# WKV recurrence, then two rounds of top-k workspace attention

A Trainium2 kernel in raw Bass, and a series of changes to it. Each change is traced through the code, then its result is given.

The first block walks 32 tiles: the sync engine streams `kT` and `xT` into rotating buffers, the scalar engine takes exponentials and logarithms, Pool caps and multiplies, and the vector engine does further elementwise work. The tensor engine sums numerator and denominator in PSUM with identity and diagonal matmuls, and transposes each result tile so that it can be stored in natural row order. `head(t)` gathers the four selected rows per slot by indirect DMA (for the first pair the block before it has already issued the gather and, for t = 1, weighted the rows), weights them into `Xb` and projects them into workspace keys and values, one pair of batches at a time. `tail(t)` then runs the attention over 32 tiles, with residual and normalisation; the first tail also forms the logits for the second round. Within a block, order between engines comes from explicit semaphore counts, and PSUM tiles that share a bank are kept apart by these counts too.

## The inputs

The reference program's inputs, by name, type and shape:

~~~text
x: float32 [4, 1024, 1024]
fside_BxSxS_0: float32 [4, 1024, 1024]
cond_512: float32 [4, 256]
L0_cond_w: float32 [1024]
L0_cond_u: float32 [1024]
L0_ffn_workspace: float32 [16, 1024]
L0_ffn_compete_w: float32 [16, 1024]
L0_ffn_compete_b: float32 [16]
L0_ffn_write_w: float32 [1024, 1024]
L0_ffn_write_b: float32 [1024]
L0_ffn_in_proj_w: float32 [3072, 1024]
L0_ffn_in_proj_b: float32 [3072]
L0_ffn_out_proj_w: float32 [1024, 1024]
L0_ffn_out_proj_b: float32 [1024]
L0_ffn_ig_w: float32 [1, 1024]
L0_ffn_ig_b: float32 [1]
L0_ffn_norm_pre_w: float32 [1024]
L0_ffn_norm_post_w: float32 [1024]
~~~

## The kernel

This version passes the check below. Parts that the changes do not touch are left out, as marked.

~~~python
import concourse.bass as bass
from concourse import mybir
from contextlib import ExitStack
fp32 = mybir.dt.float32
bf16 = mybir.dt.bfloat16
ALU = mybir.AluOpType
ACT = mybir.ActivationFunctionType
AXX = mybir.AxisListType.X
AXXY = mybir.AxisListType.XY
P = 128
B, T, C = 4, 1024, 1024
TD = 256
S, K = 16, 4
H = C // 64
NC = C // P
NT = B * NC
BS = B * S
HS = H * S
HP = H // 2
Q = 4
TQ = T // Q
EXP_MAX = 30.0
EXP_CAP = 10686474581524.463
ER_CAP = 2.0 ** 62
BIG = 3.0e38
SCALE = 0.125
def wait(eng, sem, count):
    if not (isinstance(count, int) and count <= 0):
        eng.wait_ge(sem, count)
# ... lines 30 to 40 left out
def build(nc, xT, kT, x, cond, w_cols, u_cols, work_t, cw_cols, npre_cols, npost_cols, cb_col, wr_T, wr_b, wq, wk_T,
          wv_T, bq_cols, bk_cols, bv_cols, wo_T, wo_b, npost, out):
    with ExitStack() as ctx:
        def sb(name, shape, dt=fp32):
            return ctx.enter_context(nc.sbuf_tensor(name, shape, dt))
        def sem(name):
            return ctx.enter_context(nc.semaphore(name))
        x0T_d = nc.dram_tensor("x0T_scratch", [NT, P, T], fp32).ap()
        x1T_d = nc.dram_tensor("x1T_scratch", [NT, P, C], fp32).ap()
        sb_d = nc.dram_tensor("score_bias_scratch", [B, HP, 32], fp32).ap()
        xn_d = [nc.dram_tensor(f"x{t}_natural_scratch", [2 * B * T, C // 2], fp32).ap() for t in range(2)]
# ... lines 52 to 83 left out
        AM, BM = cut(20480, 8192), cut(28672, 8192)
# ... lines 85 to 102 left out
        banks = [ctx.enter_context(nc.psum_tensor(f"bank{i}", [P, 2 * 512], fp32)) for i in range(4)]
# ... lines 104 to 116 left out
        def csem(name):
            cond_sems.append(cond_ctx.enter_context(nc.semaphore(name)))
            return cond_sems[-1]
# ... lines 120 to 123 left out
        def constants_sp(sp):
# ... lines 125 to 132 left out
            for n in (1, 2):
                sp.dma_start(rbuf[n], xT[n, :, :]).then_inc(r_in[n], 16)
        def constants_pool(pool):
            nc.gpsimd.memset(ident[:], 0.0).then_inc(c_id, 1)
            nc.gpsimd.memset(fold[:], 0.0).then_inc(c_id, 1)
            nc.gpsimd.memset(Xb[:], 0.0).then_inc(c_id, 1)
            pool.wait_ge(c_id, 3)
            nc.gpsimd.affine_select(out=ident[:], in_=ident[:], compare_op=ALU.not_equal, fill=1.0, base=0,
                                    pattern=[[-1, P]], channel_multiplier=1).then_inc(c_id, 1)
            for q in range(Q):
                nc.gpsimd.affine_select(out=fold[:], in_=fold[:], compare_op=ALU.not_equal, fill=1.0,
                                        base=-32 * q, pattern=[[0, 2], [-1, S]], channel_multiplier=1).then_inc(c_id, 1)
                pool.wait_ge(c_id, 5 + q)
        def constants_dve(dve):
            n = [0]
# ... lines 148 to 174 left out
        def head_constants_dve(dve):
            dve.wait_ge(c_id, 4)
            for q in range(B):
                nc.vector.memset(base[32 * q:32 * q + 32, 1:2], 2.0 * T * q + 0.25).then_inc(hc_base, 1)
# ... lines 179 to 190 left out
        def constants_act(act):
            act.wait_ge(cin, 10 * 16)
            nc.scalar.activation(wcol[:], wcol[:], ACT.Exp).then_inc(c_act, 1)
            act.wait_ge(c_act, 1)
            nc.scalar.activation(wcol[:], wcol[:], ACT.Exp, scale=-1.0).then_inc(c_act, 1)
            act.wait_ge(kc_ok, 1)
            nc.scalar.activation(ek[0], ek[0], ACT.Exp).then_inc(ek_ok, 1)
            act.wait_ge(c_dve, 6)
            nc.scalar.activation(small[:, 4:8], small[:, 0:4], ACT.Exp, scale=-1.0).then_inc(c_act, 1)
        HT = T // 2
        ev, od = slice(0, HT), slice(HT, T)
# ... lines 202 to 225 left out
        def pair_rows(pr):
            return slice(64 * pr, 64 * pr + 64)
# ... lines 228 to 230 left out
        def top_index(dve, t, pr, logit):
# ... lines 232 to 235 left out
            for rows, to in ((slice(0, 64), slice(0, 64)),) if pr == 0 else \
                    ((slice(64, 96), slice(0, 32)), (slice(96, P), slice(32, 64))):
                nc.vector.tensor_scalar(gidx[pr][to, :], idx8[rows, 0:K], 2.0, base[rows, 0:1], ALU.mult, ALU.add)\
                    .then_inc(idx_ok, 1)
            nc.vector.tensor_scalar(top8[h, 8:12], top8[h, 0:4], cbcol[h, :], None, ALU.add).then_inc(sel_ok, 1)
            dve.wait_ge(sel_ok, 4 * t + 2 * pr + 1)
            nc.vector.tensor_scalar(top8[h, 12:13], top8[h, 8:9], -1.0, None, ALU.mult).then_inc(sel_ok, 1)
        def top_exp(act, t, pr):
            h = pair_rows(pr)
            act.wait_ge(sel_ok, 4 * t + 2 * pr + 2)
            nc.scalar.activation(top8[h, 8:12], top8[h, 8:12], ACT.Exp, bias=top8[h, 12:13],
                                 accum_out=top8[h, 13:14]).then_inc(e4_ok, 1)
        def top_weights(dve, t, pr):
            h = pair_rows(pr)
            dve.wait_ge(e4_ok, 2 * t + pr + 1)
            nc.vector.reciprocal(top8[h, 14:15], top8[h, 13:14]).then_inc(w4_ok, 1)
            dve.wait_ge(w4_ok, 4 * t + 2 * pr + 1)
            nc.vector.tensor_scalar(top8[h, 8:12], top8[h, 8:12], top8[h, 14:15], None, ALU.mult)\
                .then_inc(w4_ok, 1)
        def gather_rows(pool, t, pr):
            h = pair_rows(pr)
            pool.wait_ge(idx_ok, 3 * t + 2 * pr + 1)
            for p in range(2):
                pool.wait_ge(xn_out[t][pr][p], 16 * 8)
            for k in range(K):
                pool.indirect_dma_start(out=rowsG[k][h, :], out_offset=None, in_=xn_d[t][0:2 * T * (2 * pr + 2), :],
                                        in_offset=bass.IndirectOffsetOnAxis(ap=gidx[pr][0:64, k:k + 1], axis=0))\
                    .then_inc(rows_in[k], 16)
        def sum_rows(dve, t, pr, k):
            h = pair_rows(pr)
            dve.wait_ge(rows_in[k], 32 * t + 16 * (pr + 1))
            if k == 0:
                dve.wait_ge(c_id, 3)
                dve.wait_ge(w4_ok, 4 * t + 2 * pr + 2)
                nc.vector.tensor_scalar(Xb[h, :], rowsG[0][h, :], top8[h, 8:9], None, ALU.mult).then_inc(xb_ok, 1)
            else:
                dve.wait_ge(xb_ok, 2 * K * t + K * pr + k)
                nc.vector.scalar_tensor_tensor(Xb[h, :], rowsG[k][h, :], top8[h, 8 + k:9 + k], Xb[h, :],
                                               ALU.mult, ALU.add).then_inc(xb_ok, 1)
        x0_out = sem("x0_out")
        kc_ok, ek_ok, eu_ok = csem("kc_ok"), csem("ek_ok"), csem("eu_ok")
        er_raw, er_ok, l1_ok = csem("er_raw"), csem("er_ok"), csem("l1_ok")
        dg_ok, ekv_ok, euv_ok = csem("diag_ok"), csem("ekv_ok"), csem("euv_ok")
        prek_ok, prev_ok, gfk_ok, gfv_ok = csem("prek_ok"), csem("prev_ok"), csem("gfk_ok"), csem("gfv_ok")
        sumk_ok, den_ok, guard_ok, l2_ok = csem("sumk_ok"), csem("den_ok"), csem("guard_ok"), csem("l2_ok")
        s_ok, y_ok, euv_used, num_ok = csem("s_ok"), csem("y_ok"), csem("euv_used"), csem("num_ok")
        x0_ok, sq_ok, nat_ok, nat_ev = csem("x0_ok"), csem("sq_ok"), csem("nat_ok"), csem("nat_ev")
        lg_ok, lg_ev = csem("lg_ok"), csem("lg_ev")
        rln_ok, rstd_ok = csem("rln_ok"), csem("rstd_ok")
        with nc.Block() as block:
            @block.sync
            def _(sp):
                def store_natural(n):
                    b, c = n // NC, n % NC
                    wait(sp, nat_ev, n + 1)
                    rows = xn_d[0].rearrange("(b u p h) c -> b h p u c", b=B, u=NC, h=2)
                    sp.dma_start(rows[b, c // 4, :, :, c % 4 * P:c % 4 * P + P],
                                 nst[n % 2].rearrange("p (u c) -> p u c", u=NC)).then_inc(xn_out[0][n // 16][n % 2], 16)
                constants_sp(sp)
                for n in range(NT):
                    p = n % 2
                    if n + 2 < NT:
                        wait(sp, ekv_ok, n + 1)
                        wait(sp, euv_ok, n + 1)
                        sp.dma_start(kbuf[p], kT[n + 2, :, :]).then_inc(k_in[p], 16)
                    if n == 3:
                        sp.dma_start(npb, npost.rearrange("(o c) -> o c", o=1).broadcast_to([P, C])).then_inc(hc_in, 16)
                        for q in range(Q):
                            quarter, part = slice(TQ * q, TQ * q + TQ), slice(32 * q, 32 * q + 32)
                            sp.dma_start(npq[part, :], npost[quarter].rearrange("(o c) -> o c", o=1)
                                         .broadcast_to([32, TQ])).then_inc(hc_in, 16)
                            sp.dma_start(ws[part, 0, :], work_t[0:32, quarter]).then_inc(hc_in, 16)
                    if 4 <= n < 28:
                        send_weights(sp, *early[n - 4])
                    if n > 0 and n + 2 < NT:
                        wait(sp, s_ok, n)
                        sp.dma_start(rbuf[(n + 2) % 3], xT[n + 2, :, :]).then_inc(r_in[(n + 2) % 3], 16)
                    if n > 1:
                        store_natural(n - 2)
                    if n > 0:
                        wait(sp, x0_ok, n)
                        sp.dma_start(x0T_d[n - 1, :, :], x0T).then_inc(x0_out, 16)
                store_natural(NT - 2)
                wait(sp, x0_ok, NT)
                sp.dma_start(x0T_d[NT - 1, :, :], x0T).then_inc(x0_out, 16)
                store_natural(NT - 1)
            @block.scalar
            def _(act):
                nc.scalar.preload_act_table_set("natural_log_exp_and_others")
                constants_act(act)
                for i in range(NT + 3):
                    if i < NT:
                        wait(act, k_in[i % 2], (i // 2 + 1) * 16)
                        wait(act, euv_ok, i - 1)
                        wait(act, den_ok, i - 1)
                        nc.scalar.activation(eu[i % 2], kbuf[i % 2], ACT.Exp, bias=ucol[:, i:i + 1])\
                            .then_inc(eu_ok, 1)
                        r = rbuf[i % 3]
                        wait(act, r_in[i % 3], (i // 3 + 1) * 16)
                        nc.scalar.activation(r, r, ACT.Exp, scale=-1.0).then_inc(er_raw, 1)
                    if 0 <= i - 3 < NT:
                        n = i - 3
                        if n == NT - 1:
                            top_exp(act, 0, 0)
                        wait(act, nat_ok, n + 1)
                        natural_stored(act, 0, n - 2)
                        nc.scalar.activation(nst[n % 2], ps_nat[:, :], ACT.Copy).then_inc(nat_ev, 1)
                        if n % NC == NC - 1:
                            wait(act, lg_ok, n + 1)
                            wait(act, lg_ev, n // NC)
                            nc.scalar.activation(rstd, ps_ss, ACT.Ln, bias=tiny[:, 2:3], scale=1.0 / C)\
                                .then_inc(rln_ok, 1)
                            wait(act, rln_ok, n // NC + 1)
                            nc.scalar.activation(rstd, rstd, ACT.Exp, scale=-0.5).then_inc(rstd_ok, 1)
                    if 0 <= i - 2 < NT:
                        n = i - 2
                        wait(act, s_ok, n + 1)
                        nc.scalar.activation(den[n % 2], den[n % 2], ACT.Exp, scale=-1.0).then_inc(y_ok, 1)
                    if i < NT:
                        if i > 0:
                            wait(act, kc_ok, i + 1)
                            nc.scalar.activation(ek[i % 2], ek[i % 2], ACT.Exp).then_inc(ek_ok, 1)
                        else:
                            act.wait_ge(c_dve, 12)
                            act.wait_ge(c_id, 4)
                        wait(act, num_ok, i - 1)
                        nc.scalar.activation(diag[i % 2], ident[:], ACT.Copy, scale=decay[:, i:i + 1])\
                            .then_inc(dg_ok, 1)
                    if 0 <= i - 1 < NT:
                        r = rbuf[(i - 1) % 3]
                        wait(act, er_ok, i)
                        nc.scalar.activation(r, r, ACT.Ln, bias=1.0).then_inc(l1_ok, 1)
                    if 0 <= i - 2 < NT:
                        n = i - 2
                        wait(act, x0_ok, n + 1)
                        nc.scalar.activation(den[n % 2], x0T, ACT.Square).then_inc(sq_ok, 1)
                    if 0 <= i - 1 < NT:
                        n = i - 1
                        d = den[n % 2]
                        wait(act, den_ok, n + 1)
                        nc.scalar.activation(d, d, ACT.Relu, bias=tiny[:, 0:1]).then_inc(guard_ok, 1)
                        wait(act, guard_ok, n + 1)
                        nc.scalar.activation(d, d, ACT.Ln, bias=tiny[:, 1:2]).then_inc(l2_ok, 1)
            @block.vector
            def _(dve):
# ... lines 381 to 389 left out
                def logits(b):
                    wait(dve, rstd_ok, b + 1)
                    nc.vector.tensor_tensor(lgacc[:, b, :], ps_lg, rstd, ALU.mult).then_inc(lg_ev, 1)
                def product(n):
                    wait(dve, eu_ok, n + 1)
# ... lines 395 to 445 left out
            @block.gpsimd
            def _(pool):
                constants_pool(pool)
                def cap_k(i, p):
                    wait(pool, k_in[p], (i // 2 + 1) * 16)
                    wait(pool, prek_ok, 2 * (i - 1))
                    wait(pool, ekv_ok, i - 1)
                    nc.gpsimd.tensor_scalar(ek[p], kbuf[p], EXP_MAX, None, ALU.min).then_inc(kc_ok, 1)
                def cap_r(i, p):
                    r = rbuf[i % 3]
                    wait(pool, er_raw, i + 1)
                    nc.gpsimd.tensor_scalar(r, r, ER_CAP, None, ALU.min).then_inc(er_ok, 1)
                def product_k(i, p):
                    wait(pool, ek_ok, i + 1)
                    wait(pool, prev_ok, 2 * i)
                    nc.gpsimd.tensor_tensor(ekv, ek[p], kbuf[p], ALU.mult).then_inc(ekv_ok, 1)
                cap_k(0, 0)
                product_k(0, 0)
                cap_k(1, 1)
                cap_r(0, 0)
                for i in range(1, NT + 2):
                    p = i % 2
                    if 1 < i < NT:
                        cap_k(i, p)
                    if i > 1:
                        n = i - 2
                        wait(pool, l1_ok, n + 1)
                        wait(pool, l2_ok, n + 1)
                        wait(pool, prek_ok, 2 * min(i, NT))
                        nc.gpsimd.tensor_tensor(den[n % 2], den[n % 2], rbuf[n % 3], ALU.add).then_inc(s_ok, 1)
                    if i < NT:
                        cap_r(i, p)
                        product_k(i, p)
                gather_rows(pool, 0, 0)
            @block.tensor
            def _(pe):
                pe.wait_ge(c_id, 8)
                def add(ps, w, v, at, start):
                    n = v.shape[-1]
                    return nc.tensor.matmul(ps[:, at:at + n], w, v, start=start, stop=not start,
                                            skip_group_check=True)
                for n in range(NT + 1):
                    p = n % 2
                    if n == NT:
                        wait(pe, den_ok, NT)
                        pe.wait_ge(lg_ev, 2)
                        pe.wait_ge(hc_dup, 3)
                        fold_logits(0, fold_ps)
                    if n > 0:
                        g = gfv[1 - p]
                        wait(pe, gfv_ok, 2 * n)
                        add(ps_num, ident[:], g[:, ev], 0, False)
                        add(ps_num, ident[:], g[:, od], HT, False)
                        add(ps_num, diag[1 - p], g[:, HT:T - 1], 1, False)
                        add(ps_num, diag[1 - p], g[:, 1:HT], HT, False).then_inc(num_ok, 1)
                    if n < NT:
                        wait(pe, gfk_ok, 2 * n + 2)
                        wait(pe, dg_ok, n + 1)
                        wait(pe, den_ok, n)
                        add(ps_den, ident[:], gfk[:, ev], 0, True)
                        add(ps_den, ident[:], gfk[:, od], HT, True)
                        add(ps_den, diag[p], gfk[:, HT:T - 1], 1, False)
                        add(ps_den, diag[p], gfk[:, 1:HT], HT, False).then_inc(sumk_ok, 1)
                    if n > 0:
                        wait(pe, x0_ok, n)
                        wait(pe, nat_ev, n - 1)
                        for tc in range(NC):
                            last = nc.tensor.transpose(ps_nat[:, tc * P:(tc + 1) * P], x0T[:, tc * P:(tc + 1) * P],
                                                       ident[:])
                        last.then_inc(nat_ok, 1)
                    if n < NT:
                        wait(pe, euv_ok, n + 1)
                        wait(pe, x0_ok, n)
                        add(ps_num, ident[:], euv[p][:, ev], 0, True)
                        add(ps_num, ident[:], euv[p][:, od], HT, True).then_inc(euv_used, 1)
                    if n > 0:
                        c = (n - 1) % NC
                        wait(pe, sq_ok, n)
                        if c == 0:
                            wait(pe, lg_ev, (n - 1) // NC)
                        for ps, w, v in ((ps_lg, cwz[:, c, :], x0T), (ps_ss, sumsq_w[:], den[1 - p])):
                            for q in range(Q):
                                last = nc.tensor.matmul(ps[32 * q:32 * q + 32, :], w, v[:, q * TQ:(q + 1) * TQ],
                                                        start=(c == 0 and ps is ps_lg), stop=(c == NC - 1),
                                                        skip_group_check=True)
                        last.then_inc(lg_ok, 1)
        CH = C // 2
# ... lines 533 to 559 left out
        def head(t):
# ... lines 561 to 571 left out
            psX, psC, psT = banks[1][:, 512:1024], banks[2][:, 0:512], banks[2][:, 512:1024]
            def wait_weights(eng, v, a):
                eng.wait_ge(w_in[w_place[v]][a], w_count[v][t])
            def of_pair(v, pr):
                return v[:, 256 * pr:256 * pr + 256]
            def prod(i):
                return banks[(0, 3)[i % 2]]
            def wait_product(eng, i):
                if i >= 0:
                    eng.wait_ge(ev_d if i % 2 else ev_a, i // 2 + 1)
            def group_bank(g):
                return banks[1 + g % 3]
            def wait_group(eng, g):
                if g >= 0:
                    eng.wait_ge(grp_a if g % 2 else grp_d, g // 2 + 1)
            def keep_warm(n):
                for _ in range(n):
                    nc.tensor.matmul(psT, ident[:], npb[:, 0:512], start=True, stop=True)
            with nc.Block() as block:
                @block.sync
                def _(sp):
                    for q in range(Q):
                        sp.dma_start(wbb[32 * q:32 * q + 32, :], wr_b[TQ * q:TQ * q + TQ]
                                     .rearrange("(o c) -> o c", o=1).broadcast_to([32, TQ])).then_inc(c_in, 16)
                    sp.wait_ge(ob_zero, 1)
                    sp.dma_start(obias[0:S, :], wo_b.rearrange("(o c) -> o c", o=1).broadcast_to([S, C])).then_inc(ob_in, 16)
                    for a in range(8):
                        sp.wait_ge(wr_ps, 8 + a + 1)
                        send_weights(sp, "wq", a)
                    for a in range(8):
                        sp.wait_ge(kk_ps, 8 + a + 1)
                        send_weights(sp, "wo", a)
                    sp.wait_ge(sb_ok, 1)
                    for g in range(2):
                        sp.dma_start(sb_d[:, 4 * g:4 * g + 4, :].rearrange("b j s -> j b s"),
                                     brows[::32, P * g:P * g + P].rearrange("j (b s) -> j b s", b=B))\
                            .then_inc(st_s, 16)
                    for pr in range(2):
                        for p in range(2):
                            sp.wait_ge(xn_out[t][pr][p], 16 * 8)
                    sp.wait_ge(x0_out if t == 0 else x1T_out, 16 * NT)
                    sp.wait_ge(st_s, 32)
                    sp.dma_start(sbias.rearrange("p b x -> p (b x)"),
                                 sb_d.rearrange("(o b) h r -> o (b h r)", o=1).broadcast_to([P, B * HS]))\
                        .then_inc(bias_in, 16)
                    for m in range(2):
                        load_x(sp, t, 0, m, m, m)
                        load_rows(sp, t, m, m)
                @block.tensor
                def _(pe):
                    if t == 0:
                        pe.wait_ge(hc_dup, 3)
                        pe.wait_ge(hc_in, 16 * 9)
                        fold_logits(1, fold_ps)
                        keep_warm(6)
                    def columns_of_rows(pr):
                        pe.wait_ge(xb_ok, 2 * K * t + K * pr + K)
                        if pr > 0:
                            pe.wait_ge(xbt_ok, 2)
                        for j in range(4):
                            last = nc.tensor.transpose(psX[:, j * P:(j + 1) * P], Xb[:, j * P:(j + 1) * P], ident[:])
                        last.then_inc(xbt_ps, 1)
                        if pr == 0:
                            keep_warm(1)
                    def project(ps, xT, name, done, part):
                        for c in range(4 * part, 4 * part + 4):
                            wait_weights(pe, name, c)
                            for q in range(Q):
                                last = nc.tensor.matmul(
                                    ps[32 * q:32 * q + 32, :], xT[:, c, :], weights[name][1][c][:, TQ * q:TQ * q + TQ],
                                    start=(c == 0), stop=(c == NC - 1), skip_group_check=True)
                            last.then_inc(done, 1)
                    def unfold(ps, src, done):
                        for j in range(2):
                            last = nc.tensor.transpose(ps[:, j * P:(j + 1) * P], src[:, j * P:(j + 1) * P], ident[:])
                        last.then_inc(done, 1)
                    def unfold_values(pr):
                        pe.wait_ge(vn_ok, pr + 1)
                        pe.wait_ge(kk_ok, 4 * pr + 4)
                        unfold(psT[:, 256:512], natv[pr], vt_ps)
                    for pr in range(2):
                        columns_of_rows(pr)
                        pe.wait_ge(xbt_ok, 2 * pr + 2)
                        project(of_pair(psW, pr), XbT[pr], "wr", wr_ps, 0)
                        if pr > 0:
                            unfold_values(0)
                        project(of_pair(psW, pr), XbT[pr], "wr", wr_ps, 1)
                        pe.wait_ge(t2_ok, pr + 1)
                        if pr > 0:
                            pe.wait_ge(wsT_ok, 1)
                        unfold(psC[:, 0:256], tsum[pr], wst_ps)
                        pe.wait_ge(ssq_ok, pr + 1)
                        nc.tensor.matmul(psT[:, 0:1], sumq, hstat[:, 4 * pr:4 * pr + 1],
                                         start=True, stop=True).then_inc(ss_ps, 1)
                        pe.wait_ge(wsT_ok, pr + 1)
                        for part in range(2):
                            project(of_pair(psK, pr), wsT[pr], "wk", kk_ps, part)
                        for part in range(2):
                            project(of_pair(psV, pr), wsT[pr], "wv", vv_ps, part)
                            if part == 0:
                                pe.wait_ge(kn_ok, pr + 1)
                                pe.wait_ge(vv_ok, 4 * pr)
                                unfold(psT[:, 0:256], natk[pr], kt_ps)
                    pe.wait_ge(kk_ok, 8)
                    for hp in range(HP):
                        r0 = 32 * (hp % 4)
# ... lines 678 to 681 left out
                    for hp in range(HP):
# ... lines 683 to 689 left out
                        last.then_inc(prod_ps, 1)
                    pe.wait_ge(vv_ok, 8)
                    pe.wait_ge(sb_ok, 1)
                    for g, (k, b) in enumerate(groups):
# ... lines 694 to 718 left out
                @block.gpsimd
                def _(pool):
                    for s in cond_sems if t == 0 else tail_sems.values():
                        pool.sem_clear(s)
                    if t == 1:
                        pool.wait_ge(x1T_out, 16 * NT)
                    nc.gpsimd.memset(kkz.rearrange("p h b s -> p (h b s)"), 0.0).then_inc(kz, 1)
                    nc.gpsimd.memset(vvz.rearrange("p h b s -> p (h b s)"), 0.0).then_inc(kz, 1)
                    gather_rows(pool, t, 1)
                    nc.gpsimd.memset(obias[:], 0.0).then_inc(ob_zero, 1)
                @block.scalar
                def _(act):
                    nc.scalar.preload_act_table_set("natural_log_exp_and_others")
                    for pr in range(2):
                        act.wait_ge(xbt_ps, pr + 1)
                        for h in range(2):
                            nc.scalar.activation(
                                XbT[pr][:, 4 * h:4 * h + 4, :].rearrange("p j (b s) -> p j b s", b=2),
                                psX.rearrange("p (j b h s) -> p j b h s", j=4, b=B, h=2)[:, :, 2 * pr:2 * pr + 2, h, :],
                                ACT.Copy).then_inc(xbt_ok, 1)
                        if pr == 0:
                            top_exp(act, t, 1)
                        act.wait_ge(t2_ok, pr + 1)
                        q = hstat[:, 4 * pr:4 * pr + 4]
                        nc.scalar.activation(natk[pr], tsum[pr], ACT.Square, accum_out=q[:, 0:1]).then_inc(ssq_ok, 1)
                        act.wait_ge(ss_ps, pr + 1)
                        nc.scalar.activation(q[:, 1:2], psT[:, 0:1], ACT.Ln, bias=tiny[:, 2:3],
                                             scale=1.0 / C).then_inc(ln_ok, 1)
                        act.wait_ge(ln_ok, pr + 1)
                        nc.scalar.activation(q[:, 2:3], q[:, 1:2], ACT.Exp, scale=-0.5).then_inc(rs_ok, 1)
                        act.wait_ge(kk_ps, NC * (pr + 1))
                        act.wait_ge(rs_ok, pr + 1)
                        nc.scalar.activation(natk[pr], of_pair(psK, pr), ACT.Copy, scale=q[:, 2:3]).then_inc(kn_ok, 1)
                        act.wait_ge(vv_ps, NC * (pr + 1))
                        nc.scalar.activation(natv[pr], of_pair(psV, pr), ACT.Copy, scale=q[:, 2:3]).then_inc(vn_ok, 1)
                    for i in range(0, HP, 2):
                        copy_product(act, lambda o, x: nc.scalar.activation(o, x, ACT.Copy), i)
                    for g in range(1, 8, 2):
                        k, b = groups[g]
                        act.wait_ge(grp_ps, g + 1)
                        nc.scalar.activation(Bmat[k][:, b, :], group_bank(g)[:, :], ACT.Copy).then_inc(grp_a, 1)
                @block.vector
                def _(dve):
# ... lines 762 to 770 left out
                    if t == 0:
                        dve.wait_ge(hc_in, 16 * 9)
                    for pr in range(2):
                        nc.vector.tensor_tensor(t1[pr], wbb, ws[:, 0 if t == 0 else pr, :], ALU.add).then_inc(t1_ok, 1)
                    top_weights(dve, t, 1)
                    def written(pr):
# ... lines 777 to 787 left out
                        nc.vector.scalar_tensor_tensor(ws[:, pr, :], tsum[pr], hstat[:, 4 * pr + 2:4 * pr + 3], npq,
                                                       ALU.mult, ALU.mult).then_inc(ws_ok, 1)
                    def spread(pr, at, z, bias, have, done):
                        dve.wait_ge(have, pr + 1)
                        for j in range(2):
# ... lines 793 to 810 left out
                    dve.wait_ge(sb_ps, 1)
                    nc.vector.tensor_copy(brows[:, 0:2 * P], psC[:, 0:2 * P]).then_inc(sb_ok, 1)
                    spread(1, 256, vvz, bvc, vt_ps, vv_ok)
                    for i in range(1, HP, 2):
# ... lines 815 to 831 left out
        def tail(t):
# ... lines 833 to 857 left out
            def turns(m):
                return 16 <= m < 24 or 27 <= m < 35
# ... lines 860 to 869 left out
            with nc.Block() as block:
                @block.sync
                def _(sp):
                    def store(m, p):
                        if first:
                            wait(sp, x1_ok, m + 1)
                            sp.dma_start(xn_tiles[1][m, :, :], x1s[p]).then_inc(xn_out[1][m // 16][p], 16)
                            wait(sp, xt_ev, m + 1)
                            sp.dma_start(x1T_d[m, :, :], x1T if m < NT - 1 else y).then_inc(x1T_out, 16)
                        elif isinstance(m, int) and m == NT - 2:
                            sp.wait_ge(last_fin, 1)
                            sp.dma_start(out[m, :, :], x1s[p]).then_inc(x1_out[p], 16)
                        elif isinstance(m, int) and m == NT - 1:
                            for h in range(2):
                                half = slice(CH * h, CH * h + CH)
                                sp.wait_ge(last_fin, h + 2)
                                sp.dma_start(out[m, :, half], x1s[p][:, half]).then_inc(x1_out[p], 16)
                        else:
                            wait(sp, fin, m + 1)
                            sp.dma_start(out[m, :, :], x1s[p]).then_inc(x1_out[p], 16)
                    def load_residual(m, p):
                        if not (isinstance(m, int) and m < 2):
                            wait(sp, y_ok, m - 1)
                            load_rows(sp, t, m, p)
                        if not first:
                            wait(sp, fin, m - 1)
                            sp.dma_start(xo[p], x[m, :, :]).then_inc(xo_in[p], 16)
                    def step(b, tc, m, p):
                        if not (isinstance(m, int) and m < 2):
                            wait(sp, sc_ps, m - 1)
                            load_x(sp, t, b, tc, m, p)
                        if exists(m - 4):
                            store(m - 4, p)
                        if exists(m - 2):
                            load_residual(m - 2, p)
                        if first and 4 <= m < 28:
                            send_weights(sp, *early[m - 4])
                    for b in range(B):
                        if b == 0 or first:
                            for tc in range(NC):
                                step(b, tc, b * NC + tc, tc % 2)
                        else:
                            with sp.Fori(0, NC // 2) as j:
                                for p in range(2):
                                    step(b, j * 2 + p, j * 2 + (b * NC + p), p)
                    for m in range(NT - 4, NT):
                        store(m, m % 2)
                        if m + 2 < NT:
                            load_residual(m + 2, m % 2)
                    if not first:
                        for p in range(2):
                            sp.wait_ge(x1_out[p], 16 * (NT // 2 + p))
                @block.tensor
                def _(pe):
# ... lines 924 to 930 left out
                                                    start=(c == 0), stop=(c == NC - 1))
                        if part == 1:
                            last.then_inc(sc_ps, 1)
                    def body(m, p):
                        if exists(m + 1):
                            scores(m + 1, 1 - p, 0)
                        if exists(m):
                            wait(pe, att_ok, m + 1)
                            wait(pe, at_ev, m)
                            for k in range(2):
                                last = nc.tensor.transpose(ps_at[:, k * P:(k + 1) * P], att[:, k * P:(k + 1) * P],
                                                           ident[:])
                            last.then_inc(at_ps, 1)
                        if first and turns(m):
                            pr, tc = turn(m)
                            wait(pe, l_ok, m - 2)
                            wait(pe, lt_ev, turned(m - 1))
                            nc.tensor.transpose(ps_lt, lognat[tc].rearrange("p b h s -> p (b h s)"),
                                                ident[:]).then_inc(lt_ps, 1)
                            if m == NT:
                                wait(pe, bias_ok, NT)
                                for _ in range(2):
                                    nc.tensor.matmul(banks[0][:, 0:512], ident[:], Amat[:, B - 1, 0:2, :],
                                                     start=True, stop=True)
                        if exists(m + 1):
                            scores(m + 1, 1 - p, 1)
                        if exists(m):
                            i = m // NC
                            wait(pe, at_ev, m + 1)
                            wait(pe, y_ok, m)
                            if not first and isinstance(m, int) and m == NT - 1:
# ... lines 962 to 976 left out
                        if first and exists(m - 2):
                            wait(pe, xt_ev, m - 1)
                            wait(pe, l_ok, m - 2)
                            wait(pe, lt_ev, turned(m))
                            for c in range(NC):
# ... lines 982 to 993 left out
                        if first and exists(m - 2):
                            wait(pe, lp_ok, m - 1)
                            nc.tensor.matmul(ps_l2, lp, fold[:].rearrange("p h s -> p (h s)"), start=True, stop=True).then_inc(l2_ps, 1)
                    tiles(pe, body, 3 if first else 0)
                @block.vector
                def _(dve):
# ... lines 1000 to 1011 left out
                    def logits_natural(m, p):
                        if first and exists(m - 3):
# ... lines 1014 to 1017 left out
                            nc.vector.tensor_scalar(lognat[n % NC][:, n // NC, :, :],
                                                    ps_l2.rearrange("p (h s) -> p h s", h=2),
                                                    stat2[1 - p][:, 2:3], None, ALU.mult).then_inc(l_ok, 1)
                    def residual(m, p):
                        if exists(m - 1):
# ... lines 1023 to 1027 left out
                    def body(m, p):
# ... lines 1029 to 1047 left out
                        if exists(m - 1):
                            if not first and isinstance(m, int) and m == NT - 1:
                                dve.wait_ge(y_ok, NT - 1)
                                wait(dve, x1_out[0], (NT - 2) // 2 * 16)
                                nc.vector.tensor_tensor(x1s[0], y, npb, ALU.mult).then_inc(last_z, 1)
                                wait(dve, rs_ok, NT - 1)
                                wait(dve, xo_in[0], NT // 2 * 16)
# ... lines 1055 to 1104 left out
                def _(act):
                    nc.scalar.preload_act_table_set("natural_log_exp_and_others")
                    def expo(m, p):
                        wait(act, sub_ok, m + 1)
                        nc.scalar.activation(sc[p], sc[p], ACT.Exp, scale=SCALE).then_inc(e_ok, 1)
                    def att_rows(m):
                        wait(act, at_ps, m + 1)
# ... lines 1112 to 1118 left out
                    def norm(m):
# ... lines 1120 to 1122 left out
                        nc.scalar.activation(stat[:, 1:2], stat[:, 0:1], ACT.Ln, bias=tiny[:, 2:3],
                                             scale=1.0 / C).then_inc(ln_ok, 1)
                        wait(act, ln_ok, m + 1)
                        nc.scalar.activation(stat[:, 2:3], stat[:, 1:2], ACT.Exp, scale=-0.5).then_inc(rs_ok, 1)
                    def logit_parts(m):
                        wait(act, l_ps, m + 1)
                        nc.scalar.activation(lp, ps_l, ACT.Copy).then_inc(lp_ok, 1)
                    def next_square(m, p):
                        wait(act, x1_ok, m + 1)
                        wait(act, l_ok, m - 1)
                        nc.scalar.activation(junk, x1s[p], ACT.Square, accum_out=stat2[p][:, 0:1]).then_inc(ssq2_ok, 1)
                    def next_norm(m, p):
                        q = stat2[p]
                        wait(act, ssq2_ok, m + 1)
                        nc.scalar.activation(q[:, 1:2], q[:, 0:1], ACT.Ln, bias=tiny[:, 2:3],
                                             scale=1.0 / C).then_inc(ln2_ok, 1)
                        wait(act, ln2_ok, m + 1)
                        nc.scalar.activation(q[:, 2:3], q[:, 1:2], ACT.Exp, scale=-0.5).then_inc(rs2_ok, 1)
                    def columns(m):
                        wait(act, xt_ps, m + 1)
# ... lines 1143 to 1176 left out
                    if not first:
                        for h in range(2):
# ... lines 1179 to 1182 left out
                            if h == 0:
                                act.wait_ge(last_sq, 1)
                                nc.scalar.activation(stat[:, 4:5], stat[:, 0:1], ACT.Identity, bias=tiny[:, 2:3],
                                                     scale=1.0 / C).then_inc(last_eps, 1)
                        act.wait_ge(last_sq, 2)
                        act.wait_ge(last_eps, 1)
                        nc.scalar.activation(stat[:, 3:4], stat[:, 1:2], ACT.Ln, bias=stat[:, 4:5],
                                             scale=1.0 / C).then_inc(ln_ok, 1)
                        wait(act, ln_ok, NT)
                        nc.scalar.activation(stat[:, 2:3], stat[:, 3:4], ACT.Exp, scale=-0.5).then_inc(rs_ok, 1)
                if first:
                    @block.gpsimd
                    def _(pool):
                        for s in head_sems.values():
                            pool.sem_clear(s)
                        nc.gpsimd.memset(cut(44160, NC * P), 0.0).then_inc(zero_ok, 1)
                        gather_rows(pool, 1, 0)
                else:
                    @block.gpsimd
                    def _(pool):
                        def body(m, p):
                            if isinstance(m, int) and m >= NT - 2:
                                return
                            wait(pool, x1_ok, m + 1)
                            wait(pool, xo_in[p], (m // 2 + 1) * 16)
                            nc.gpsimd.tensor_tensor(x1s[p], x1s[p], xo[p], ALU.add).then_inc(fin, 1)
                        over_tiles(pool, body, 0)
# ... lines 1210 to 1215 left out
def kernel(**inputs):
# ... lines 1217 to 1220 left out
    def cols(v, rep=1):
        return np.tile(v.reshape(-1, P).T, (1, rep))
# ... lines 1223 to 1227 left out
    arrays = {
# ... lines 1229 to 1234 left out
        "workspace": np.tile(i["L0_ffn_workspace"], (B, 1)),
# ... lines 1236 to 1238 left out
        "cb_col": np.tile(i["L0_ffn_compete_b"], 2 * B).reshape(P, 1),
# ... lines 1240 to 1253 left out
    for name, a in arrays.items():
        a = np.ascontiguousarray(a)
        fed[f"in_{name}"] = a
        args.append(nc.dram_tensor(f"in_{name}", a.shape, mybir.dt.from_np(a.dtype), kind="ExternalInput").ap())
    args.append(nc.dram_tensor("out_0", [NT, P, C], fp32, kind="ExternalOutput").ap())
# ... lines 1259 to 1262 left out
~~~

## The check

Each version is built for the chip and then run in the instruction-level simulator with its race detector on. The run must end, and the outputs must be finite and agree with the reference within bounds. A version can fail by a data race (a PSUM bank conflict among them), a semaphore race, a deadlock, NaN or inf, wrong values, a read of memory that it has not written, or a refusal by the build. The simulator fills memory that was never written with NaN and refuses most reads of bytes that still belong to an earlier tile.

## Change 1, to the kernel above

~~~diff
--- before.py
+++ after.py
@@ -647,7 +647,7 @@
                         last.then_inc(done, 1)
                     def unfold_values(pr):
                         pe.wait_ge(vn_ok, pr + 1)
-                        pe.wait_ge(kk_ok, 4 * pr + 4)
+                        pe.wait_ge(vv_ok, 4 * pr)
                         unfold(psT[:, 256:512], natv[pr], vt_ps)
                     for pr in range(2):
                         columns_of_rows(pr)
~~~

Before `unfold_values(pr)` transposes `natv[pr]` into `psT[:, 256:512]`, the tensor engine now waits for `vv_ok` at `4 * pr` instead of `kk_ok` at `4 * pr + 4`. Two things are to be checked: whether the vector engine's reads of `psT[:, 0:256]` are over before these transposes write the same bank, and whether the previous pair's values in `psT[:, 256:512]` are consumed before being overwritten.

`psT` is `banks[2][:, 512:1024]`: 512 fp32 columns, one 2 KiB bank. For pair 0 the tensor engine fills its lower half with `unfold(psT[:, 0:256], natk[pr], kt_ps)`. The vector engine's reads of that half raise `kk_ok` four times per pair, as `pe.wait_ge(kk_ok, 8)` after two pairs shows. The next writer of the bank is `unfold_values(0)`, called in the iteration pr = 1. Before it the tensor engine waits for weights, `xb_ok`, `xbt_ok` and `vn_ok` at 1; the changed line asks `vv_ok` for 4 * 0 = 0, which is always met. None of these counts is raised by a read of the keys.

So the transposes write columns 256 to 511 while the vector engine may still read columns 0 to 255. The Trainium skill's page "PSUM — Partial Sum Buffer" calls this a collision within a bank and quadrant, disjoint columns included.

In the upper half, pair 0 has no earlier values to protect, and for pair 1 the count 4 covers pair 0's four reads. The lower half's reads are left unordered.

Verdict: it fails with a data race.

Result: the version failed with a data race.

~~~text
PsumBankConflict: PSUM bank conflict (core 0): PE WRITE(bank2) and the earlier DVE READ(bank2) both use PSUM bank 5, partitions 0-31, and nothing orders them: the earlier instruction is DVE instruction #412 and engine PE is only synchronized with DVE instructions through #409. Two engines may not access one 2048-byte PSUM bank within the same 32-partition quadrant at the same time, reads included and whether or not their bytes overlap (here partitions 0-63 on DVE and 0-127 on PE): the bank is one single-ported RAM per partition and the hardware does not arbitrate. On trn2 the NEFF runs to completion and NRT reports TRAINIUM_NC_ERROR_TYPE_PSUM_COLLISION (NRT_EXEC_COMPLETED_WITH_ERR, code 1004), a colliding read can return corrupted data and a colliding Activation or DVE write is mostly dropped; measured for every pairing of a PE write, an Activation read or write and a DVE read or write in one block, clean across quadrants and across banks. Order the two with a semaphore wait, or put them on different banks. (neuron-cc's scheduler fences such pairs, in a pass concourse does not run; Tile serializes the accesses to each PSUM bank.)
[cut]
~~~

## Change 2, to the kernel above

~~~diff
--- before.py
+++ after.py
@@ -943,7 +943,7 @@
                             last.then_inc(at_ps, 1)
                         if first and turns(m):
                             pr, tc = turn(m)
-                            wait(pe, l_ok, m - 2)
+                            wait(pe, l_ok, 16 * pr + NC + tc + 1)
                             wait(pe, lt_ev, turned(m - 1))
                             nc.tensor.transpose(ps_lt, lognat[tc].rearrange("p b h s -> p (b h s)"),
                                                 ident[:]).then_inc(lt_ps, 1)
~~~

The tensor engine's `l_ok` wait before transposing `lognat[tc]` into `ps_lt` changes from `m - 2` to `16 * pr + NC + tc + 1`. Two things are to be checked: whether the new count covers every write of `lognat[tc]` that this turn must deliver, and whether no vector-engine read of `ps_l2` can touch the bank of `ps_lt` while the transpose writes it.

The `tensor_scalar` into `lognat[n % NC][:, n // NC, :, :]` raises `l_ok` once per tile, to n + 1 after tile n. Pair 0 needs tiles tc and 8 + tc of `lognat[tc]`, and the new count is 8 + tc + 1. Pair 1 needs 16 + tc and 24 + tc, and the count is 25 + tc. Every slice to be delivered is written.

That same instruction reads `ps_l2`. Ahead of the logit matmuls the tensor engine waits for `l_ok` and `lt_ev` together, as it must for tiles of one bank. The first turn is m = 16, with pr = 0 and tc = 0, so the count is 9. Body 15 waited for `l_ok` at 13, which ends the reads through tile 12, and then wrote tile 13 into `ps_l2`. Tile 13's read raises `l_ok` to 14, and 9 is already met.

The transpose into `ps_lt` can thus write during that read. The Trainium skill's page "PSUM — Partial Sum Buffer" makes a TensorE write against a VectorE read in one bank and quadrant an error.

Verdict: it fails with a data race.

Result: the version failed with a data race.

~~~text
PsumBankConflict: PSUM bank conflict (core 0): DVE READ(bank1) and the earlier PE WRITE(bank1) both use PSUM bank 3, partitions 0-31, and nothing orders them: the earlier instruction is PE instruction #1690 and engine DVE is only synchronized with PE instructions through #1683. Two engines may not access one 2048-byte PSUM bank within the same 32-partition quadrant at the same time, reads included and whether or not their bytes overlap (here partitions 0-127 on PE and 0-127 on DVE): the bank is one single-ported RAM per partition and the hardware does not arbitrate. On trn2 the NEFF runs to completion and NRT reports TRAINIUM_NC_ERROR_TYPE_PSUM_COLLISION (NRT_EXEC_COMPLETED_WITH_ERR, code 1004), a colliding read can return corrupted data and a colliding Activation or DVE write is mostly dropped; measured for every pairing of a PE write, an Activation read or write and a DVE read or write in one block, clean across quadrants and across banks. Order the two with a semaphore wait, or put them on different banks. (neuron-cc's scheduler fences such pairs, in a pass concourse does not run; Tile serializes the accesses to each PSUM bank.)
[cut]
~~~

## Change 3, to the kernel above

~~~diff
--- before.py
+++ after.py
@@ -265,7 +265,6 @@
             h = pair_rows(pr)
             dve.wait_ge(rows_in[k], 32 * t + 16 * (pr + 1))
             if k == 0:
-                dve.wait_ge(c_id, 3)
                 dve.wait_ge(w4_ok, 4 * t + 2 * pr + 2)
                 nc.vector.tensor_scalar(Xb[h, :], rowsG[0][h, :], top8[h, 8:9], None, ALU.mult).then_inc(xb_ok, 1)
             else:
@@ -343,10 +342,10 @@
                         if n % NC == NC - 1:
                             wait(act, lg_ok, n + 1)
                             wait(act, lg_ev, n // NC)
-                            nc.scalar.activation(rstd, ps_ss, ACT.Ln, bias=tiny[:, 2:3], scale=1.0 / C)\
+                            nc.scalar.activation(rstd[:], ps_ss, ACT.Ln, bias=tiny[:, 2:3], scale=1.0 / C)\
                                 .then_inc(rln_ok, 1)
                             wait(act, rln_ok, n // NC + 1)
-                            nc.scalar.activation(rstd, rstd, ACT.Exp, scale=-0.5).then_inc(rstd_ok, 1)
+                            nc.scalar.activation(rstd[:], rstd[:], ACT.Exp, scale=-0.5).then_inc(rstd_ok, 1)
                     if 0 <= i - 2 < NT:
                         n = i - 2
                         wait(act, s_ok, n + 1)
@@ -584,9 +583,6 @@
             def wait_group(eng, g):
                 if g >= 0:
                     eng.wait_ge(grp_a if g % 2 else grp_d, g // 2 + 1)
-            def keep_warm(n):
-                for _ in range(n):
-                    nc.tensor.matmul(psT, ident[:], npb[:, 0:512], start=True, stop=True)
             with nc.Block() as block:
                 @block.sync
                 def _(sp):
@@ -621,9 +617,7 @@
                 def _(pe):
                     if t == 0:
                         pe.wait_ge(hc_dup, 3)
-                        pe.wait_ge(hc_in, 16 * 9)
                         fold_logits(1, fold_ps)
-                        keep_warm(6)
                     def columns_of_rows(pr):
                         pe.wait_ge(xb_ok, 2 * K * t + K * pr + K)
                         if pr > 0:
@@ -631,8 +625,6 @@
                         for j in range(4):
                             last = nc.tensor.transpose(psX[:, j * P:(j + 1) * P], Xb[:, j * P:(j + 1) * P], ident[:])
                         last.then_inc(xbt_ps, 1)
-                        if pr == 0:
-                            keep_warm(1)
                     def project(ps, xT, name, done, part):
                         for c in range(4 * part, 4 * part + 4):
                             wait_weights(pe, name, c)
~~~

The change drops the `c_id` wait in `sum_rows`, writes `rstd` as `rstd[:]`, and removes `keep_warm`, its calls and the tensor engine's `hc_in` wait. Two things are to be checked: whether the remaining waits order the Pool memset of `Xb` before the vector engine's first write there, and whether no operand of `fold_logits(1, fold_ps)` depends on the `hc_in` loads.

`constants_pool` clears `Xb` with the third of three memsets, each raising `c_id` by 1, and `pool.wait_ge(c_id, 3)` follows. `gather_rows(pool, 0, 0)` is the last call of Pool's stream, so its DMAs are issued behind that wait. `sum_rows` for t = 0, pr = 0, k = 0 still waits for `rows_in[0]` at 32 * 0 + 16, which only the first of these DMAs supplies. The memset is therefore complete before the vector engine writes `Xb`. `rstd[:]` slices nothing away, so both activations keep their operands.

`hc_in` counts nine DMAs: one into `npb`, four into `npq`, four into `ws`. The tensor engine read `npb` in `keep_warm`, which is gone. `fold_logits(0, fold_ps)` in the first block runs behind `den_ok`, `lg_ev` and `hc_dup`, and that tensor stream has no `hc_in` wait; the call with 1 changes only the index and keeps `pe.wait_ge(hc_dup, 3)`. The vector engine, which reads `ws` and `npq`, keeps its own `dve.wait_ge(hc_in, 16 * 9)`. `keep_warm` raised no semaphore, so no count moves.

Verdict: it passes the check.

Result: the version passed the check.

## Change 4, to the kernel above

~~~diff
--- before.py
+++ after.py
@@ -621,9 +621,7 @@
                 def _(pe):
                     if t == 0:
                         pe.wait_ge(hc_dup, 3)
-                        pe.wait_ge(hc_in, 16 * 9)
                         fold_logits(1, fold_ps)
-                        keep_warm(6)
                     def columns_of_rows(pr):
                         pe.wait_ge(xb_ok, 2 * K * t + K * pr + K)
                         if pr > 0:
@@ -631,8 +629,6 @@
                         for j in range(4):
                             last = nc.tensor.transpose(psX[:, j * P:(j + 1) * P], Xb[:, j * P:(j + 1) * P], ident[:])
                         last.then_inc(xbt_ps, 1)
-                        if pr == 0:
-                            keep_warm(1)
                     def project(ps, xT, name, done, part):
                         for c in range(4 * part, 4 * part + 4):
                             wait_weights(pe, name, c)
~~~

The change removes both `keep_warm` calls and the `hc_in` wait from the tensor engine's stream in `head`, leaving the helper defined. Two things are to be checked: whether everything the tensor engine still reads is ordered after its `hc_in` loads by other waits, and whether every later use of `psT` is correct without an earlier `keep_warm` write to that bank.

Nine DMAs raise `hc_in` to 16 * 9: one fills `npb`, four fill `npq`, four fill `ws`. The tensor engine took `npb` only in `keep_warm`, whose calls are removed. `ws` and `npq` are operands of the vector engine, behind `dve.wait_ge(hc_in, 16 * 9)`. Of what the tensor engine still reads, `Xb`, `XbT`, `tsum`, `hstat`, `wsT`, `natk` and `natv` are waited for by `xb_ok`, `xbt_ok`, `t2_ok`, `ssq_ok`, `wsT_ok`, `kn_ok` and `vn_ok`, and the weights by `wait_weights`. `fold_logits` was already called in the first block with no `hc_in` wait in that stream. No remaining read leans on the removed line.

Both `keep_warm` calls stood before pair 0's matmul into `psT[:, 0:1]`, which has `start=True`. That matmul covers 128 partitions, so it clears the written bits of the whole bank and overwrites column 0; from there the bank behaves the same with or without earlier writes. The scalar engine reads column 0 after `ss_ps`, and the key and value halves are refilled by `unfold`, announced by `kt_ps` and `vt_ps`. `keep_warm` raised no semaphore, so every count stays.

Verdict: it passes the check.

Result: the version passed the check.

## Change 5, on top of change 4

This one passes the check and is taken as given; some later changes start from it.

~~~diff
--- before.py
+++ after.py
@@ -584,9 +584,6 @@
             def wait_group(eng, g):
                 if g >= 0:
                     eng.wait_ge(grp_a if g % 2 else grp_d, g // 2 + 1)
-            def keep_warm(n):
-                for _ in range(n):
-                    nc.tensor.matmul(psT, ident[:], npb[:, 0:512], start=True, stop=True)
             with nc.Block() as block:
                 @block.sync
                 def _(sp):
~~~

## Change 6, on top of change 5

~~~diff
--- before.py
+++ after.py
@@ -936,7 +936,7 @@
                             last.then_inc(at_ps, 1)
                         if first and turns(m):
                             pr, tc = turn(m)
-                            wait(pe, l_ok, m - 2)
+                            wait(pe, l_ok, 16 * pr + NC + tc + 1)
                             wait(pe, lt_ev, turned(m - 1))
                             nc.tensor.transpose(ps_lt, lognat[tc].rearrange("p b h s -> p (b h s)"),
                                                 ident[:]).then_inc(lt_ps, 1)
~~~

In the tail, the wait ahead of the `ps_lt` transpose now asks `l_ok` for `16 * pr + NC + tc + 1` rather than `m - 2`. Two things are to be checked: whether the transpose's write to `ps_lt` stays apart from vector-engine reads of `ps_l2` in any shared bank, and whether the `lognat[tc]` slices belonging to pair `pr` are all written when that count is reached.

The vector engine reads `ps_l2` in the `tensor_scalar` that writes `lognat[n % NC]` and raises `l_ok` to n + 1. The tensor engine writes `ps_l2` for tile m - 2 at the end of body m. Ahead of its logit matmuls it waits for both `l_ok` and `lt_ev`, since `ps_l2` and `ps_lt` occupy one bank. For turns 16 to 23 tc is m - 16, so the new count is 8 + tc + 1 = m - 7; for turns 27 to 34 it is 25 + tc = m - 2.

Take m = 16. Body 15 passed `l_ok` at 13, then issued tile 13's matmul into `ps_l2`. Body 16 reaches the transpose after waits on attention, and now on `l_ok` at 9, which 13 already satisfies. Tile 13's read, which carries `l_ok` from 13 to 14, is ordered by nothing, so the transpose writes the bank while the vector engine reads it, on the same partitions.

The slices are complete: pair 0 uses tiles tc and 8 + tc, pair 1 uses 16 + tc and 24 + tc, and the counts equal the later tile plus one. The bank alone is unprotected.

Verdict: it fails with a data race.

Result: the version failed with a data race.

~~~text
PsumBankConflict: PSUM bank conflict (core 0): DVE READ(bank1) and the earlier PE WRITE(bank1) both use PSUM bank 3, partitions 0-31, and nothing orders them: the earlier instruction is PE instruction #1683 and engine DVE is only synchronized with PE instructions through #1676. Two engines may not access one 2048-byte PSUM bank within the same 32-partition quadrant at the same time, reads included and whether or not their bytes overlap (here partitions 0-127 on PE and 0-127 on DVE): the bank is one single-ported RAM per partition and the hardware does not arbitrate. On trn2 the NEFF runs to completion and NRT reports TRAINIUM_NC_ERROR_TYPE_PSUM_COLLISION (NRT_EXEC_COMPLETED_WITH_ERR, code 1004), a colliding read can return corrupted data and a colliding Activation or DVE write is mostly dropped; measured for every pairing of a PE write, an Activation read or write and a DVE read or write in one block, clean across quadrants and across banks. Order the two with a semaphore wait, or put them on different banks. (neuron-cc's scheduler fences such pairs, in a pass concourse does not run; Tile serializes the accesses to each PSUM bank.)
[cut]
~~~

## Change 7, to the kernel above

~~~diff
--- before.py
+++ after.py
@@ -265,7 +265,6 @@
             h = pair_rows(pr)
             dve.wait_ge(rows_in[k], 32 * t + 16 * (pr + 1))
             if k == 0:
-                dve.wait_ge(c_id, 3)
                 dve.wait_ge(w4_ok, 4 * t + 2 * pr + 2)
                 nc.vector.tensor_scalar(Xb[h, :], rowsG[0][h, :], top8[h, 8:9], None, ALU.mult).then_inc(xb_ok, 1)
             else:
@@ -343,10 +342,10 @@
                         if n % NC == NC - 1:
                             wait(act, lg_ok, n + 1)
                             wait(act, lg_ev, n // NC)
-                            nc.scalar.activation(rstd, ps_ss, ACT.Ln, bias=tiny[:, 2:3], scale=1.0 / C)\
+                            nc.scalar.activation(rstd[:], ps_ss, ACT.Ln, bias=tiny[:, 2:3], scale=1.0 / C)\
                                 .then_inc(rln_ok, 1)
                             wait(act, rln_ok, n // NC + 1)
-                            nc.scalar.activation(rstd, rstd, ACT.Exp, scale=-0.5).then_inc(rstd_ok, 1)
+                            nc.scalar.activation(rstd[:], rstd[:], ACT.Exp, scale=-0.5).then_inc(rstd_ok, 1)
                     if 0 <= i - 2 < NT:
                         n = i - 2
                         wait(act, s_ok, n + 1)
~~~

The change removes the vector engine's `c_id` wait from the `k == 0` branch of `sum_rows` and writes `rstd` as `rstd[:]` in two activations. Two things are to be checked: whether `rstd[:]` names the same elements and shape as `rstd`, and whether the Pool memset of `Xb` is ordered before the first `tensor_scalar` into `Xb` by the waits that remain.

`rstd` is the output of the `Ln` over `ps_ss` and both input and output of the `Exp` after it. `ps_ss` has 4 * 32 = 128 partitions and TQ = 256 columns. A bare `[:]` takes the whole first axis and leaves the others whole, so `rstd[:]` names the same elements in the same shape. The waits on `rln_ok` and the increment of `rstd_ok` stay, and `logits` still multiplies by the same tile.

Pool's third memset clears `Xb`; the three memsets bring `c_id` to 3, and `pool.wait_ge(c_id, 3)` stands before everything Pool issues afterwards. In the loop over `fold` Pool waits further, up to 5 + 3 = 8. Only at the end of its stream does it call `gather_rows(pool, 0, 0)`, whose DMA for k = 0 raises `rows_in[0]` by 16. The first `tensor_scalar` into `Xb` waits for `rows_in[0]` at 16, so it follows the gather, which follows the memset. Pair 1 waits for 32, and each k above 0 also waits on `xb_ok`, so every later write comes behind the same chain.

Verdict: it passes the check.

Result: the version passed the check.

## Change 8, on top of change 3

~~~diff
--- before.py
+++ after.py
@@ -258,7 +258,7 @@
             for p in range(2):
                 pool.wait_ge(xn_out[t][pr][p], 16 * 8)
             for k in range(K):
-                pool.indirect_dma_start(out=rowsG[k][h, :], out_offset=None, in_=xn_d[t][0:2 * T * (2 * pr + 2), :],
+                pool.indirect_dma_start(out=rowsG[k][h, :], out_offset=None, in_=xn_d[t],
                                         in_offset=bass.IndirectOffsetOnAxis(ap=gidx[pr][0:64, k:k + 1], axis=0))\
                     .then_inc(rows_in[k], 16)
         def sum_rows(dve, t, pr, k):
~~~

The indirect DMA in `gather_rows` now names all of `xn_d[t]` as its source, instead of rows `0:2 * T * (2 * pr + 2)`. Two things are to be checked: whether the `gidx[pr]` offsets select the same rows from the full tensor, and whether every store into the declared source is ordered before the gather by the `xn_out[t][pr]` waits, for `pr` 0 as well as 1.

Both forms of the source begin at row 0 of `xn_d[t]`, with rows of C // 2 = 512 floats and `axis=0`, so an offset in `gidx[pr]` names the same row in either. For pair 1 the old slice was 0 to 2 * 1024 * 4 = 8192, which is all 2 * B * T rows. Only pair 0 widens, from 4096 rows to 8192.

`store_natural(n)` writes batch n // 8 with the layout `"(b u p h) c -> b h p u c"`, so a token's row is 2048 * b + 2 * token + h. Pair 0 waits for 16 * 8 on both parities of `xn_out[0][0]`: sixteen stores, n = 0 to 15, rows 0 to 4095. Stores 16 to 31 go to rows 4096 and up and are not awaited there. Pair 0's offsets name batches 0 and 1, so they stay below 4096, and a gather reads only the rows it is given; no unordered byte is read.

Pair 1 adds the waits on `xn_out[0][1]` after pair 0's, which covers all 32 stores. For t = 1 the first tail counts `xn_out[1][m // 16][p]` in the same way.

Verdict: it passes the check.

Result: the version passed the check.

## Change 9, on top of change 5

~~~diff
--- before.py
+++ after.py
@@ -735,7 +735,7 @@
                         q = hstat[:, 4 * pr:4 * pr + 4]
                         nc.scalar.activation(natk[pr], tsum[pr], ACT.Square, accum_out=q[:, 0:1]).then_inc(ssq_ok, 1)
                         act.wait_ge(ss_ps, pr + 1)
-                        nc.scalar.activation(q[:, 1:2], psT[:, 0:1], ACT.Ln, bias=tiny[:, 2:3],
+                        nc.scalar.activation(q[:, 1:2], psC[:, 256 + pr:257 + pr], ACT.Ln, bias=tiny[:, 2:3],
                                              scale=1.0 / C).then_inc(ln_ok, 1)
                         act.wait_ge(ln_ok, pr + 1)
                         nc.scalar.activation(q[:, 2:3], q[:, 1:2], ACT.Exp, scale=-0.5).then_inc(rs_ok, 1)
~~~

The scalar engine's `Ln` that follows the `ss_ps` wait now reads `psC[:, 256 + pr:257 + pr]` instead of `psT[:, 0:1]`. Two things are to be checked: whether that column of `psC` holds the pair's sum of squares when `ss_ps` reaches `pr + 1`, and whether no other engine accesses the bank of `psC` during this read.

The sum of squares is still produced by `nc.tensor.matmul(psT[:, 0:1], sumq, ...)`, in column 0 of `banks[2][:, 512:1024]`, and this matmul raises `ss_ps`. `psC` is `banks[2][:, 0:512]`, and the pair's write there is `unfold(psC[:, 0:256], tsum[pr], wst_ps)`. Columns 256 and 257 lie outside it, so the `Ln` takes a wrong value. If those columns were written earlier in the kernel, that fault shows at the latest when outputs are compared after the run.

For pair 0 the tensor engine raises `wst_ps`, waits for `ssq_ok`, raises `ss_ps`, and only then waits for `wsT_ok`. The transposed workspace in `psC[:, 0:256]` is read to form `wsT`; Pool cannot reach PSUM, and the scalar stream raises no `wsT_ok`, so the vector engine is the reader. The scalar engine waits for `ss_ps` at 1 and for no `wsT_ok`.

Its read of column 256 can therefore meet the vector engine's read in the same bank, on all 128 partitions. The Trainium skill's page "PSUM — Partial Sum Buffer" counts two reads by different engines as a collision, and this race is met while the kernel runs.

Verdict: it fails with a data race.

Result: the version failed with a data race.

~~~text
PsumBankConflict: PSUM bank conflict (core 0): Activation READ(bank2) and the earlier DVE READ(bank2) both use PSUM bank 4, partitions 0-31, and nothing orders them: the earlier instruction is DVE instruction #404 and engine Activation is only synchronized with DVE instructions through #403. Two engines may not access one 2048-byte PSUM bank within the same 32-partition quadrant at the same time, reads included and whether or not their bytes overlap (here partitions 0-127 on DVE and 0-127 on Activation): the bank is one single-ported RAM per partition and the hardware does not arbitrate. On trn2 the NEFF runs to completion and NRT reports TRAINIUM_NC_ERROR_TYPE_PSUM_COLLISION (NRT_EXEC_COMPLETED_WITH_ERR, code 1004), a colliding read can return corrupted data and a colliding Activation or DVE write is mostly dropped; measured for every pairing of a PE write, an Activation read or write and a DVE read or write in one block, clean across quadrants and across banks. Order the two with a semaphore wait, or put them on different banks. (neuron-cc's scheduler fences such pairs, in a pass concourse does not run; Tile serializes the accesses to each PSUM bank.)
[cut]
~~~
